# A change to a kernel

A Trainium2 kernel in raw Bass. Each change is traced through the code before it is run; then its result is given, and at the end why.

## The inputs

From the reference program:

~~~python
kernel_name = 'mk_gnn_resnorm_d4_gnn_r8_9682b7'
~~~

The reference program's inputs, by name, type and shape:

~~~text
x: float32 [12500, 128]
src: int32 [200000]
dst: int32 [200000]
L0_gnn_Wl1: float32 [128, 128]
L0_gnn_bl1: float32 [128]
L0_gnn_Wr1: float32 [128, 128]
L0_gnn_br1: float32 [128]
L0_gnn_att1: float32 [128]
L0_gnn_bias1: float32 [128]
L0_gnn_Wl2: float32 [128, 128]
L0_gnn_bl2: float32 [128]
L0_gnn_Wr2: float32 [128, 128]
L0_gnn_br2: float32 [128]
L0_gnn_att2: float32 [128]
L0_gnn_bias2: float32 [128]
L1_gnn_w_weight: float32 [128, 128]
L1_gnn_w_bias: float32 [128]
L1_gnn_a_weight: float32 [256]
L1_gnn_a_bias: float32 [1]
L1_gnn_trans_weight: float32 [128, 256]
L1_gnn_trans_bias: float32 [128]
L1_gnn_ln_gamma: float32 [128]
L1_gnn_ln_beta: float32 [128]
L2_gnn_W1: float32 [1, 256]
L2_gnn_b1: float32 [1]
L2_gnn_W2: float32 [128, 128]
L2_gnn_b2: float32 [128]
L2_gnn_w_ih: float32 [384, 128]
L2_gnn_w_hh: float32 [384, 128]
L2_gnn_b_ih: float32 [384]
L2_gnn_b_hh: float32 [384]
L3_gnn_W_src: float32 [128, 128]
L3_gnn_W_dst: float32 [128, 128]
L3_gnn_attn: float32 [8, 16]
L3_gnn_W_out: float32 [128, 128]
L3_gnn_b_out: float32 [128]
L3_gnn_gamma: float32 [128]
L3_gnn_beta: float32 [128]
~~~

## The kernel

This version passes the check below. Parts that the changes do not touch are left out, as marked.

~~~python
from contextlib import ExitStack
import concourse.bass as bass
from concourse import mybir
F32 = mybir.dt.float32
BF16 = mybir.dt.bfloat16
I32 = mybir.dt.int32
ALU = mybir.AluOpType
ACT = mybir.ActivationFunctionType
AX = mybir.AxisListType
P = 128
NEG = -1.0e30
SLOPE = 0.2
LN_EPS = 1e-5
G = 16
U = 4
PEEL = 2 * U
CH = 4
NCH = G // CH
LEAD = 10
AW = 136
XW = 130
NSUM = 4
NBB = 7
HALVES = ((0, 4), (4, NBB))
def view(ap, free):
    return bass.AP(ap.tensor, ap.offset, [tuple(ap.ap[0])] + [tuple(f) for f in free])
# ... lines 27 to 31 left out
    def slot(self, lag=0, slots=U):
# ... lines 33 to 37 left out
        self.sem, self.each, self.base = sem, each, base
    def at(self, it, k=0, lag=0):
        if isinstance(it, int):
            it = Turn(it)
        value = self.base + self.each * (it.n - lag) + k + 1
        if it.j is None:
            return (self.sem, value) if it.n >= lag else None
        return self.sem, it.j * (self.each * U) + value
# ... lines 46 to 48 left out
    def sem(self, it, lag=0):
        n = it if isinstance(it, int) else it.n
        return self.sems[(n - lag) % len(self.sems)]
    def at(self, it, lag=0):
        if isinstance(it, int):
            it = Turn(it)
        value = self.base + self.gain * ((it.n - lag) // len(self.sems) + 1)
        if it.j is None:
            return (self.sem(it, lag), value) if it.n >= lag else None
        return self.sem(it, lag), it.j * self.gain + value
# ... lines 59 to 61 left out
    def sem(self, name):
        if name not in self.sems:
            self.sems[name], self.spent[name] = self.new(name), 0
        return self.sems[name]
    def events(self, name, each, n):
        sem = self.sem(name)
# ... lines 68 to 79 left out
        self.sem, self.n = sem, 0
    def did(self, ins):
        ins.then_inc(self.sem, 1)
        self.n += 1
        return self.so_far()
    def so_far(self):
        return (self.sem, self.n) if self.n else None
class On:
    def __init__(self, eng, anchor):
        self.eng, self.anchor = eng, anchor
    def wait_ge(self, point):
        if point is not None:
            self.eng.wait_ge(*point)
    def hold_ge(self, point):
        if point is not None:
            self.eng.wait_ge(*point)
            if not isinstance(point[1], int):
                self.eng.sem_inc(self.anchor, 1)
# ... lines 98 to 105 left out
def build(nc, a, out):
    N = a["x"].shape[0]
    T = a["src"].shape[0]
    NB = -(-N // P)
# ... lines 110 to 112 left out
    NG = S // G
    assert T == S and NG % U == 0 and NB % NBB == 0
    GC = P // G
    NBT = NB // NBB
# ... lines 117 to 129 left out
    gather_b = dram("gather_b", (NB * P, P))
# ... lines 131 to 134 left out
    with ExitStack() as ctx:
        counts = Counts(lambda name: ctx.enter_context(nc.semaphore(name)))
        anchor = counts.sem("wait_anchor")
        def sb(name, shape, dt=F32):
            return ctx.enter_context(nc.sbuf_tensor(name, shape, dt))
        bank = [ctx.enter_context(nc.psum_tensor(f"bank{n}", [P, 512], F32)) for n in range(8)]
# ... lines 141 to 145 left out
        minus_half = sb("minus_half", [P, NBB])
        agg = sb("agg", [P, NB, AW])
# ... lines 148 to 161 left out
        att = sb("att", [P, P])
        logit = sb("logit", [P, P])
# ... lines 164 to 179 left out
        stats = sb("stats", [P, NBB, 6])
        moments = sb("moments", [P, NBB, 2])
        rstd = sb("rstd", [P, 2, NBB])
        norm_in = sb("norm_in", [P, 2, 2 * NBB])
        norm_by = sb("norm_by", [P, 2, 2 * NBB])
        recip = sb("recip", [P, 8 * NBB])
        col3 = sb("col3", [P, 3 * SC])
        tcoli = sb("tcoli", [P, SC], I32)
        hT_own = sb("hT", [P, NBB * P])
# ... lines 189 to 193 left out
        tile3 = lambda n: node_tile(n).rearrange("p (b f) -> p b f", b=NBB)
        flat3 = lambda x: x[:, :, :].rearrange("p a b -> p (a b)")
        hT = [hT_own, flat3(oh_t)[:, 0:NBB * P]]
        wcol = lambda n, k=1: param[:, n * P:(n + k) * P]
        bias3 = lambda n: view(wcol(n), [(0, NBB), (1, P)])
        nodes = lambda t: agg[:, t * NBB:(t + 1) * NBB, 0:P]
        def row_bcast(x, off=0, n=P):
            return bass.AP(x.tensor, x.offset + off, [(0, P), (1, n)])
        def one_col(x, off=0):
            return bass.AP(x.tensor, x.offset + off, [(1, P), (1, 1)])
        def one_value(x):
            return bass.AP(x.tensor, 0, [(0, P), (1, 1)])
        def blocks(ap2d, t):
            return ap2d[t * NBB * P:(t + 1) * NBB * P, :].rearrange("(b p) f -> p b f", p=P)
# ... lines 208 to 431 left out
            own.did(e.tensor_copy(t["lo"], t["sqi"]))
# ... lines 433 to 522 left out
            def turn(it):
                u, i = it.slot(), it.number()
                w.hold_ge(L.acc.at(it, G - 1, lag=U))
                w.hold_ge(L.tab.at(it, lag=U))
                e.dma_start(edge_sb[:, u, :], edge_tab[bass.ds(i, 1), :, :].rearrange("o p k -> (o p) k")).then_inc(L.tab.sem(it), 16)
                e.dma_start(oh_rows[0:3, u, :], onehot_tab[:, bass.ds(i * (G * P), G * P)]).then_inc(L.tab.sem(it), 16)
                e.dma_start(row_sb[0:1, u, 0:L.rw], L.row_tab[bass.ds(i, 1), :]).then_inc(L.tab.sem(it), 16)
                for hd in range(L.heads):
                    e.dma_start(step_sb[hd * G:(hd + 1) * G, u, 0:L.SW], step_tab[bass.ds(i * G, G), 0:L.SW]).then_inc(L.tab.sem(it), 16)
                if it.j is None:
                    for table, z0, z1 in L.zeroing[it.n::PEEL]:
                        e.dma_start(table[z0 * P:z1 * P, :].rearrange("(p b) f -> p (b f)", p=P), zeros[:, 0:(z1 - z0) * XW]
                                    ).then_inc(L.zeroed, 16)
# ... lines 536 to 539 left out
            def turn(it):
                u = it.slot()
                w.hold_ge(L.tab.at(it))
                for c in range(NCH):
                    w.hold_ge(L.block.at(it, c, lag=U))
                    for g in range(c * CH, (c + 1) * CH):
                        w.hold_ge(L.side.at(it, g - LEAD) if g >= LEAD else L.side.at(it, g + G - LEAD, lag=1))
                        e.indirect_dma_start(rows[:, u, g, 0:L.width], None, L.src_rows,
                                             bass.IndirectOffsetOnAxis(ap=edge_sb[:, u, g:g + 1].bitcast(I32), axis=0)
                                             ).then_inc(L.gat[c].sem(it), 16)
            turns(e, NG, 0, turn)
        def pe_edges(e, L):
            w = On(e, anchor)
            w.wait_ge(L.opened.at(0))
            RW = L.RW
# ... lines 555 to 705 left out
        def dve_edges(e, L):
# ... lines 707 to 725 left out
            def times_att(it, c):
                if not (L.vector and it.runs(0, NG)):
                    return
                x3 = lrelu[:, c % 2, :].rearrange("p (g n) -> p g n", g=CH)
# ... lines 730 to 772 left out
            def turn(it):
# ... lines 774 to 949 left out
        def sp_sources(e, S_):
            w = On(e, anchor)
            w.wait_ge(S_.open.at(0))
            def turn(it):
                u, i = it.slot(), it.number()
                w.hold_ge(S_.block.at(it, G - 1, lag=U))
                w.hold_ge(S_.same_made.at(it, G - 1, lag=U))
                w.hold_ge(S_.aim_f.at(it, lag=U))
                w.hold_ge(S_.tab.at(it, lag=U))
                e.dma_start(edge_sb[:, u, :], edge_tab[bass.ds(i, 1), :, :].rearrange("o p k -> (o p) k")).then_inc(S_.tab.sem(it), 16)
                e.dma_start(oh_rows[0:3, u, :], onehot_tab[:, bass.ds(i * (G * P), G * P)]).then_inc(S_.tab.sem(it), 16)
                e.dma_start(S_.src_rows[0:4, u, :], source_tab[:, bass.ds(i * (G * P), G * P)]).then_inc(S_.tab.sem(it), 16)
                e.dma_start(row_sb[0:1, u, 0:R1], row_tab1[bass.ds(i, 1), :]).then_inc(S_.tab.sem(it), 16)
# ... lines 963 to 967 left out
        def pool_sources(e, S_):
# ... lines 969 to 972 left out
            def turn(it):
                if not it.runs(1, NG):
                    return
                for g in range(G):
                    k = g % NSUM
                    if g % 2 == 0:
                        w.hold_ge(S_.ready.at(it, g // 2, lag=1))
                    w.hold_ge(S_.scattered(it, k, g // NSUM - G // NSUM))
                    e.indirect_dma_start(scatter_s[k], bass.IndirectOffsetOnAxis(ap=S_.target[:, it.slot(1), g:g + 1], axis=0),
                                         S_.summed[:, g % 8, :], None, compute_op=ALU.add).then_inc(S_.into[k], 16)
            turns(e, NG, 1, turn)
        def pe_sources(e, S_):
# ... lines 985 to 988 left out
            def turn(it):
# ... lines 990 to 994 left out
                for c in range(NCH):
# ... lines 996 to 1013 left out
                    if now:
                        w.wait_ge(S_.onehot_s.at(it, c))
                        w.wait_ge(S_.select.at(it, c * CH - 1) if c else S_.select.at(it, G - 1, lag=1))
                        for k in range(CH):
                            ins = e.matmul(bank[5][:, k * P:k * P + NB], S_.oh_s[:, k * P:(k + 1) * P], dst_score[:, :],
# ... lines 1019 to 1022 left out
                        for h in (2 * c, 2 * c + 1):
                            w.hold_ge(S_.onehot_t.at(it, c))
                            w.hold_ge(S_.kept.at(it, h - 2) if h >= 2 else S_.kept.at(it, h + 6, lag=1))
                            for g in (2 * h, 2 * h + 1):
                                ins = e.matmul(bank[3 + h % 2][:, (g % 2) * XW:(g % 2 + 1) * XW],
# ... lines 1028 to 1031 left out
        def act_sources(e, S_):
# ... lines 1033 to 1036 left out
            def turn(it):
# ... lines 1038 to 1068 left out
        def dve_sources(e, S_):
# ... lines 1070 to 1073 left out
            def turn(it):
# ... lines 1075 to 1103 left out
                if now:
# ... lines 1105 to 1110 left out
                    e.scalar_tensor_tensor(logit[:, 0:G], logit[:, 0:G], SLOPE, logit[:, 0:G], ALU.mult, ALU.max).then_inc(S_.leaky.sem, 1)
                    w.wait_ge(S_.leaky.at(it))
                    e.tensor_tensor(logit[:, 0:G], logit[:, 0:G], edge_sb[:, u, 2 * G:3 * G], ALU.add).then_inc(S_.masked.sem, 1)
# ... lines 1114 to 1123 left out
                    w.wait_ge(S_.aim_f.at(it))
                    for k in range(NSUM):
                        w.wait_ge(S_.scattered(it, k, -(G // NSUM) * (U - 1)))
                    e.tensor_copy(S_.target[:, u, :], S_.target_f).then_inc(S_.aim.sem, 1)
            turns(e, NG, 1, turn)
            w.wait_ge(S_.block.at(NG - 1, G - 1))
# ... lines 1130 to 1142 stand in the diff
                self.ready = ready
                used = counted.split()
                def sig(field, name, each, times):
                    return counts.events(name, each, times) if field in used else None
                self.params = counts.landing("parameters_in", 1, params, 1)
                self.x_in = counts.landing("nodes_in", 2, loads, n) if loads else None
                self.out_saved = counts.landing("table_saved", 2, 1, n) if "out_saved" in used else None
                self.res_saved = counts.landing("residual_saved", 2, stores, n) if stores else None
                self.weights_turned = sig("weights_turned", "weights_turned", weights, 1)
# ... lines 1152 to 1160 stand in the diff
                self.turned2_kept = sig("turned2_kept", "turned_after_kept", 2, n)
                self.product = sig("product", "products", 4, n)
                self.product_out = sig("product_out", "products_out", 4, n)
                self.mixed = sig("mixed", "mixed", 2 if "mixed_out" in used else 1, n)
                self.pair = sig("pair", "sums_paired", 1, n)
                self.total = sig("total", "sums_totalled", 1, n)
# ... lines 1167 to 1186 left out
            def saved(self):
                points = [self.out_saved.at(t) for t in (NBT - 2, NBT - 1)] if self.out_saved else []
                return points + ([self.res_saved.at(t) for t in (NBT - 2, NBT - 1)] if self.res_saved else [])
        chain = Chain(counts.sem("vector_chain"))
        def load_nodes(e, x3, src, t, sem):
            lo = t * NBB * P
            e.dma_start(x3[:, 0:NBB - 1, :], src[lo:lo + (NBB - 1) * P, :].rearrange("(b p) f -> p b f", p=P)).then_inc(sem, 16)
            last = lo + (NBB - 1) * P
            rem = min(P, N - last)
            e.dma_start(x3[0:rem, NBB - 1, :], src[last:last + rem, :]).then_inc(sem, 16)
        assert 0 < N - (NB - 1) * P <= P
        def turn_nodes(e, src3, first_bank, sem):
            for q, (lo, hi) in enumerate(HALVES):
                for k in range(lo, hi):
                    ins = e.transpose(bank[first_bank + q][:, (k - lo) * P:(k - lo + 1) * P], src3[:, k, :], ident[:, :])
                ins.then_inc(sem, 1)
# ... lines 1203 to 1224 stand in the diff
            w.wait_ge(own.so_far())
            marks = [own.did(e.bn_stats(stats[:, b, :], block_of(b))) for b in range(NBB)]
            for b in range(NBB):
                w.wait_ge(marks[b])
                own.did(e.bn_aggr(moments[:, b, :], stats[:, b, :]))
            w.wait_ge(own.so_far())
            w.wait_ge(free)
            e.tensor_scalar(norm_in[:, k, 0:NBB], moments[:, :, 0], -1.0, None, ALU.mult)
            e.tensor_scalar(norm_in[:, k, NBB:2 * NBB], moments[:, :, 1], LN_EPS, None, ALU.add).then_inc(D.var.sem, 1)
        def factors_and_shifts(e, var, rstd_, shift, free, k):
            w = On(e, anchor)
            w.wait_ge(var)
            w.wait_ge(free)
            e.tensor_tensor(norm_by[:, k, NBB:2 * NBB], norm_in[:, k, NBB:2 * NBB], minus_half[:, :], ALU.pow).then_inc(rstd_[0], 1)
            w.wait_ge(rstd_)
            e.tensor_tensor(norm_by[:, k, 0:NBB], norm_in[:, k, 0:NBB], norm_by[:, k, NBB:2 * NBB], ALU.mult).then_inc(shift.sem, 1)
        def normalise(e, shifted, x3, k, done, block_of=None):
            block_of = block_of or (lambda b: x3[:, b, :])
            w = On(e, anchor)
            w.wait_ge(shifted)
            for b in range(NBB):
# ... lines 1246 to 1260 stand in the diff
                    w.wait_ge(point)
                for k in range(2 * q, min(2 * q + 2, NBB)):
                    ins = e.matmul(bank[4 + q][:, (k % 2) * 2 * P:(k % 2 + 1) * 2 * P], hT_[:, k * P:(k + 1) * P], wcol(w2, 2),
                                   start=True, stop=True)
                ins.then_inc(D.product.sem, 1)
        def both_sides(e, w, D, t, stage3, b_src, b_dst):
            w.wait_ge(D.out_saved.at(t, lag=2))
            for q in range(4):
                w.wait_ge(D.product.at(t, q))
# ... lines 1270 to 1273 left out
                if b_src is None:
                    e.tensor_copy(o, src[:, :, 0, :])
                    e.tensor_copy(side, src[:, :, 1, :]).then_inc(D.product_out.sem, 1)
                else:
                    e.tensor_tensor(o, src[:, :, 0, :], view(wcol(b_src), [(0, n), (1, P)]), ALU.add)
                    e.tensor_tensor(side, src[:, :, 1, :], view(wcol(b_dst), [(0, n), (1, P)]), ALU.add).then_inc(D.product_out.sem, 1)
        node_in = lambda t: pool_rows[:, 6176 + t % 2 * NBB * P:6176 + (t % 2 + 1) * NBB * P].rearrange("p (b f) -> p b f", b=NBB)
        src_out = lambda t: flat3((lrelu, xw)[t % 2])[:, 0:NBB * P].rearrange("p (b f) -> p b f", b=NBB)
        def sp_dense0(e, D, part, t=0):
            w = On(e, anchor)
            if part == "params":
# ... lines 1285 to 1287 left out
                e.dma_start(wcol(2), row_bcast(a["L0_gnn_bl1"])).then_inc(sem, 16)
                e.dma_start(wcol(3), row_bcast(a["L0_gnn_br1"])).then_inc(sem, 16)
                e.dma_start(att[:, :], row_bcast(a["L0_gnn_att1"])).then_inc(sem, 16)
            if part == "A":
                w.wait_ge(D.turned.at(t, 1, lag=2))
                if t == NBT - 1:
                    w.wait_ge(D.zeroed.at(0))
                load_nodes(e, node_in(t), a["x"], t, D.x_in.sem(t))
            if part == "D":
                w.wait_ge(D.product_out.at(t, 3))
                e.dma_start(blocks(gather_a, t), src_out(t)).then_inc(D.out_saved.sem(t), 16)
        def pe_dense0(e, D, part, t):
            w = On(e, anchor)
            if part == "B":
                w.wait_ge(D.params.at(0))
                w.wait_ge(D.x_in.at(t))
                w.wait_ge(D.turned_kept.at(t, 1, lag=1))
                turn_nodes(e, node_in(t), 2, D.turned.sem)
# ... lines 1306 to 1322 stand in the diff
                w.wait_ge(D.turned.at(t, 1, lag=2))
                e.memset(node_in(t)[:, NBB - 1, :], 0.0).then_inc(D.zeroed.sem, 1)
# ... lines 1325 to 1374 stand in the diff
            e.dma_start(a12[:, 1:2], one_col(a["L1_gnn_a_weight"], P)).then_inc(sem, 16)
# ... lines 1376 to 1404 stand in the diff
                        ins = e.matmul(bank[4][:, 2 * k:2 * k + 2], hT[t % 2][:, k * P:(k + 1) * P], vsb, start=True, stop=True)
# ... lines 1406 to 1419 stand in the diff
            e.tensor_tensor(s12, s12, wb, ALU.mult).then_inc(D.started.sem, 1)
            w.wait_ge(D.weights_turned.at(0, 0))
            e.tensor_copy(vsb, bank[0][:, 0:2])
# ... lines 1423 to 1444 stand in the diff
                    e.tensor_copy(agg[:, t * NBB:(t + 1) * NBB, P], ps[:, :, 1]).then_inc(D.score_out.sem, 1)
        aggT = oh_e[:, :, :].rearrange("p a b -> p (a b)")[:, 0:NBB * P]
        def sums3(t, k):
            return pool_rows[:, (t % 2 * NSUM + k) * NBB * XW:(t % 2 * NSUM + k + 1) * NBB * XW]
        def mean3(t):
            flat = (flat3(lrelu), flat3(xw), flat3(oh_t), pool_rows[:, 2 * NSUM * NBB * XW:])[t % 4]
# ... lines 1451 to 1515 left out
        def pe_dense3(e, D):
# ... lines 1517 to 1522 left out
            for r, means, first, second, products in rounds3():
# ... lines 1524 to 1532 left out
                if products:
                    w.wait_ge(D.turned2_kept.at(t, 1))
                    w.wait_ge(D.score_out.at(t, lag=1))
                    for q, (lo, hi) in enumerate(HALVES):
                        e.matmul(bank[6 + q][:, 0:(hi - lo) * P], ones_rows[0:65, :], bias_row(1, hi - lo), start=True, stop=False)
                        for k in range(lo, hi):
                            ins = e.matmul(bank[6 + q][:, (k - lo) * P:(k - lo + 1) * P], hT_out[:, k * P:(k + 1) * P], wcol(5),
                                           start=False, stop=k == hi - 1)
                    for k in range(NBB):
                        ins = e.matmul(scores3[:, 2 * k:2 * k + 2], hT_out[:, k * P:(k + 1) * P], wcol(7)[:, 0:2], start=True, stop=True)
                    ins.then_inc(D.score.sem, 1)
                if means:
# ... lines 1545 to 1548 left out
                    for q, (lo, hi) in enumerate(HALVES):
                        e.matmul(bank[4 + q][:, 0:(hi - lo) * P], ones_rows[0:65, :], bias_row(0, hi - lo), start=True, stop=False)
                        for k in range(lo, hi):
                            o = bank[4 + q][:, (k - lo) * P:(k - lo + 1) * P]
                            e.matmul(o, hT_own[:, k * P:(k + 1) * P], wcol(0), start=False, stop=False)
                            ins = e.matmul(o, aggT[:, k * P:(k + 1) * P], wcol(1), start=False, stop=k == hi - 1)
                    ins.then_inc(D.mixed.sem, 1)
        def act_dense3(e, D):
# ... lines 1557 to 1560 left out
            for r, means, first, second, products in rounds3():
                t = r - 3
                if means:
# ... lines 1564 to 1567 left out
                    for b in range(NBB):
                        ins = e.activation(mean3(r)[:, b, :], s3[:, b, 0:P], ACT.Identity, scale=recip3(r)[:, b:b + 1])
# ... lines 1570 to 1593 left out
        def dve_dense3(e, D):
            w, own = On(e, anchor), chain
            def total(t):
                s = [sums3(t, k) for k in range(NSUM)]
                den = s[0].rearrange("p (b f) -> p b f", b=NBB)[:, :, P + 1]
# ... lines 1599 to 1619 left out
            for r, means, first, second, products in rounds3():
# ... lines 1621 to 1625 left out
                if second:
                    t, a3 = r - 2, mean3(r - 2)
# ... lines 1628 to 1690 left out
        def pe_dense4(e, D):
            w = On(e, anchor)
            def turn(t):
                w.wait_ge(D.x_in.at(t))
                w.wait_ge(D.turned2_kept.at(t, 1, lag=3))
                w.wait_ge(D.turned_kept.at(t, 1, lag=1))
                turn_nodes(e, node_x(t), 0, D.turned.sem)
                w.wait_ge(D.entered.at(t))
                w.wait_ge(D.turned_kept.at(t, 3, lag=1))
                turn_nodes(e, nodes(t), 2, D.turned.sem)
# ... lines 1701 to 1728 left out
        def act_dense4(e, D):
            w = On(e, anchor)
            def halves_of_elu(t):
                w.wait_ge(D.started.at(0))
                w.wait_ge(D.entered.at(t, lag=1))
                for b in range(NBB):
                    ins = e.activation(exp3[:, b, :], nodes(t)[:, b, :], ACT.Relu, scale=minus_recip[:, t * NBB + b:t * NBB + b + 1])
# ... lines 1736 to 1784 left out
        def dve_dense4(e, D):
            w, own = On(e, anchor), chain
            def enter(t):
                w.wait_ge(D.first_done.at(t))
                own.did(e.tensor_tensor(nodes(t), nodes(t), exp3, ALU.add))
                w.wait_ge(own.so_far())
                w.wait_ge(D.kept.at(t))
                e.scalar_tensor_tensor(nodes(t), nodes(t), -1.0, kept3, ALU.add, ALU.add).then_inc(D.entered.sem, 1)
# ... lines 1793 to 1813 left out
            for r in range(NBT + 1):
# ... lines 1815 to 1828 left out
                if r < NBT:
                    marks = []
                    for k in range(NBB + 1):
# ... lines 1832 to 1835 left out
                        if k:
                            w.wait_ge(marks[k - 1])
                            e.scalar_tensor_tensor(tmp3[:, k - 1, :], tmp3[:, k - 1, :], 0.5, gates_of(k - 1)[:, 0:P],
                                                   ALU.mult, ALU.add).then_inc(D.gate_out.sem, 1)
                if r:
                    t = r - 1
                    for q in range(4):
                        n = min(2, NBB - 2 * q)
                        w.wait_ge(D.product.at(t, q))
                        e.tensor_copy(dst_side[:, t * NBB + 2 * q:t * NBB + 2 * q + n, :], view(bank[4 + q][:, P:], [(2 * P, n), (1, P)])
                                      ).then_inc(D.side_out.sem, 1)
        HW8 = P // 8
        node5 = lambda t: tile3(t % 3)
        biased5 = lambda t: tile3(3 + t % 2)
        mean5 = lambda t: tile3(5 + t % 2)
        turned5 = lambda t: (hT_own, flat3(lrelu))[t % 2]
        recip5 = flat3(oh_t)[:, 0:8 * NB]
# ... lines 1853 to 1864 stand in the diff
                e.dma_start(node5(t), blocks(res[1], t)).then_inc(D.x_in.sem(t), 16)
            load(0)
            load(1)
            load(2)
            for t in range(NBT):
                if t + 3 < NBT:
                    load(t + 3)
                lo = t * NBB * P
                last = lo + (NBB - 1) * P
                rem = min(P, N - last)
                w.wait_ge(D.normed.at(t))
                e.dma_start(out[lo:last, :].rearrange("(b p) f -> p b f", p=P), nodes(t)[:, 0:NBB - 1, :]).then_inc(D.res_saved.sem(t), 16)
                e.dma_start(out[last:last + rem, :], nodes(t)[0:rem, NBB - 1, :]).then_inc(D.res_saved.sem(t), 16)
            for t in (NBT - 2, NBT - 1):
                w.wait_ge(D.res_saved.at(t))
        def pool_dense5(e, D):
            w = On(e, anchor)
            def with_biases(t):
                w.wait_ge(D.params.at(0))
# ... lines 1884 to 1898 left out
        def pe_dense5(e, D):
            w = On(e, anchor)
            w.wait_ge(D.params.at(0))
            for t in range(NBT):
# ... lines 1903 to 1906 left out
                for q, (lo, hi) in enumerate(HALVES):
                    w.wait_ge(D.mixed_out.at(t, q, lag=2))
                    for k in range(lo, hi):
                        ins = e.matmul(bank[4 + 2 * (t % 2) + q][:, (k - lo) * P:(k - lo + 1) * P], turned5(t)[:, k * P:(k + 1) * P], wcol(0),
# ... lines 1911 to 1927 left out
        def dve_dense5(e, D):
            w, own = On(e, anchor), chain
            def enter(t):
                w.wait_ge(D.turned.at(t, 1, lag=2))
                e.tensor_tensor(mean5(t).rearrange("p b (h d) -> p (b h) d", h=8),
                                view(agg[:, t * NBB, :], [(AW, NBB), (HW8 + 1, 8), (1, HW8)]),
                                view(recip5[:, t * NBB * 8:], [(8, NBB), (1, 8), (0, HW8)]), ALU.mult).then_inc(D.entered.sem, 1)
# ... lines 1935 to 1943 left out
            for r in range(1, NBT + 2):
                if r <= NBT:
                    t = r - 1
                    w.wait_ge(D.kept.at(t))
                    for q, (lo, hi) in enumerate(HALVES):
                        w.wait_ge(D.mixed.at(t, q))
                        e.tensor_tensor(nodes(t)[:, lo:hi, :], view(bank[4 + 2 * (t % 2) + q][:, :], [(P, hi - lo), (1, P)]),
                                        biased5(t)[:, lo:hi, :], ALU.add).then_inc(D.mixed_out.sem, 1)
# ... lines 1952 to 1955 left out
                if r >= 2:
                    t = r - 2
                    w.wait_ge(D.normed1.at(t))
                    own.did(e.tensor_tensor(nodes(t), nodes(t), bias3(2), ALU.mult))
                    w.wait_ge(own.so_far())
                    e.tensor_tensor(nodes(t), nodes(t), node5(t), ALU.add).then_inc(D.used.sem, 1)
                    w.wait_ge(D.used.at(t))
                    node_statistics(e, w, D, nodes(t), 1, D.shift.at(0, norm_at(D, r - 1, 1)) if r > 2 else None)
# ... lines 1964 to 1977 stand in the diff
                   + [(sem, 16 * (G // NSUM) * NG) for sem in S1.into],
                   "out_saved weights_turned weights_kept weights_made entered turned turned_kept turned2 turned2_kept mixed kept shift normed1 normed "
                   "used score score_out pair total", weights=3)
        D3.free = D2.score_out.at(NBT - 1)
        E2 = Edges(gather_s2, 1, False, D3.saved())
        D4 = Dense(11, 1, 1, 1, 2, [E2.acc.at(NG - 1, G - 1)],
                   "out_saved weights_turned weights_kept weights_made started entered turned turned_kept turned2 turned2_kept product product_out "
# ... lines 1985 to 1990 stand in the diff
            sp_prep(e, D0)
            sp_edges(e, E0)
            sp_dense1(e, D1)
            sp_edges(e, E1)
            sp_dense2(e, D2)
# ... lines 1996 to 2002 left out
        def _(e):
# ... lines 2004 to 2009 left out
            pool_dense3(e, D3)
            pool_edges(e, E2)
            pool_dense4(e, D4)
            pool_edges(e, E3)
            pool_dense5(e, D5)
# ... lines 2015 to 2023 stand in the diff
            act_dense3(e, D3)
            act_edges(e, E2)
            act_dense4(e, D4)
            act_edges(e, E3)
            act_dense5(e, D5)
# ... lines 2029 to 2087 left out
~~~

## The check

Each version is built for the chip and then run in the instruction-level simulator with its race detector on. The run must end, and the outputs must be finite and agree with the reference within bounds. A version can fail by a data race, a semaphore race, a deadlock, NaN or inf, wrong values, a read of memory that it has not written, or a refusal by the build. The simulator fills memory that was never written with NaN and refuses most reads of bytes that still belong to an earlier tile.

## Change 1, to the kernel above

~~~diff
--- before.py
+++ after.py
@@ -1130,13 +1130,6 @@
             w.wait_ge(S_.same_made.at(NG - 1, G - 1))
             for k in range(NSUM):
                 e.wait_ge(S_.into[k], 16 * (G // NSUM) * NG)
-        def staggered():
-            yield "A", 0
-            yield "B", 0
-            for t in range(1, NBT + 1):
-                for part, b in (("A", t), ("C", t - 1), ("B", t), ("D", t - 1)):
-                    if b < NBT:
-                        yield part, b
         class Dense:
             def __init__(self, params, loads, stores, norms, halves, ready, counted, weights=0):
                 n = NBT
@@ -1152,9 +1145,9 @@
                 self.weights_kept = sig("weights_kept", "weights_kept", weights, 1)
                 self.weights_made = sig("weights_made", "weights_made", 1, 1)
                 self.started = sig("started", "vector_started", 1, 1)
+                self.divided = sig("divided", "reciprocals_made", 1, 1)
                 self.zeroed = sig("zeroed", "padding_zeroed", 1, 1)
                 self.entered = sig("entered", "nodes_ready", 1, n)
-                self.relu = sig("relu", "relu_done", 1, n)
                 self.turned = sig("turned", "nodes_turned", 2 * halves, n)
                 self.turned_kept = sig("turned_kept", "turned_kept", 2 * halves, n)
                 self.turned2 = sig("turned2", "nodes_turned_after", 2, n)
@@ -1203,22 +1196,6 @@
         def keep_half(e, dst, first_bank, q, sem):
             lo, hi = HALVES[q]
             e.copy(dst[:, lo * P:hi * P], bank[first_bank + q][:, 0:(hi - lo) * P]).then_inc(sem, 1)
-        def layer_norm(e, w, D, x3, t, k=0):
-            own = chain
-            w.wait_ge(own.so_far())
-            marks = [own.did(e.bn_stats(stats[:, b, :], x3[:, b, :])) for b in range(NBB)]
-            for b in range(NBB):
-                w.wait_ge(marks[b])
-                own.did(e.bn_aggr(moments[:, b, :], stats[:, b, :]))
-            w.wait_ge(own.so_far())
-            e.tensor_scalar(rstd[:, 0, :], moments[:, :, 1], LN_EPS, None, ALU.add).then_inc(D.var.sem, 1)
-            w.wait_ge(D.rstd.at(t, k))
-            for b in range(NBB):
-                own.did(e.tensor_scalar(x3[:, b, :], x3[:, b, :], moments[:, b, 0:1], rstd[:, 1, b:b + 1], ALU.subtract, ALU.mult))
-        def deviations(e, D, t, k=0):
-            w = On(e, anchor)
-            w.wait_ge(D.var.at(t, k))
-            e.tensor_tensor(rstd[:, 1, :], rstd[:, 0, :], minus_half[:, :], ALU.pow).then_inc(D.rstd.sem, 1)
         def node_statistics(e, w, D, x3, k, free, block_of=None):
             block_of = block_of or (lambda b: x3[:, b, :])
             own = chain
@@ -1246,15 +1223,6 @@
                 ins = e.activation(x3[:, b, :], block_of(b), ACT.Identity, bias=norm_by[:, k, b:b + 1],
                                    scale=norm_by[:, k, NBB + b:NBB + b + 1])
             ins.then_inc(done.sem, 1)
-        def weighted_mean(e, w, a3, den, eps, guard=None, sums=None):
-            own = chain
-            w.wait_ge(own.so_far())
-            own.did(e.tensor_scalar(recip[:, 0:NBB], den, eps, None, ALU.add) if guard is None else
-                    e.tensor_scalar(recip[:, 0:NBB], den, guard, None, ALU.max))
-            w.wait_ge(own.so_far())
-            own.did(e.reciprocal(recip[:, 0:NBB], recip[:, 0:NBB]))
-            w.wait_ge(own.so_far())
-            own.did(e.tensor_tensor(a3, a3 if sums is None else sums, view(recip[:, :], [(1, NBB), (0, P)]), ALU.mult))
         def project(e, w, D, t, w2, hT_, waits):
             for q in range(4):
                 for point in waits(q):
@@ -1306,17 +1274,13 @@
             if part == "D":
                 w.wait_ge(D.turned_kept.at(t, 1))
                 project(e, w, D, t, 0, hT[t % 2], lambda q: [D.product_out.at(t, q, lag=1)])
-        def act_two_turned(e, D, first_bank):
-            w = On(e, anchor)
-            for part, t in staggered():
-                if part == "A" and D.relus:
-                    w.wait_ge(D.entered.at(t))
-                    e.activation(nodes(t), nodes(t), ACT.Relu).then_inc(D.relu.sem, 1)
-                if part == "B":
-                    w.wait_ge(D.product.at(t, 3, lag=2))
-                    for q in (0, 1):
-                        w.wait_ge(D.turned.at(t, q))
-                        keep_half(e, hT[t % 2], first_bank(t), q, D.turned_kept.sem)
+        def act_dense0(e, D):
+            w = On(e, anchor)
+            for t in range(NBT):
+                w.wait_ge(D.product.at(t, 3, lag=2))
+                for q in (0, 1):
+                    w.wait_ge(D.turned.at(t, q))
+                    keep_half(e, hT[t % 2], 2, q, D.turned_kept.sem)
         def dve_dense0(e, D, part, t):
             w = On(e, anchor)
             if part == "A":
@@ -1325,50 +1289,72 @@
             if part == "D":
                 w.wait_ge(D.params.at(0))
                 both_sides(e, w, D, t, src_out(t), 2, 3)
+        recip_nodes = logit[:, 0:NB]
         def sp_dense1(e, D):
             w = On(e, anchor)
             sem = D.params.sem(0)
-            for point in D.ready:
+            for point in D.free:
                 w.wait_ge(point)
             e.dma_start(wcol(0), a["L0_gnn_Wl2"]).then_inc(sem, 16)
             e.dma_start(wcol(1), a["L0_gnn_Wr2"]).then_inc(sem, 16)
             e.dma_start(wcol(2), row_bcast(a["L0_gnn_bl2"])).then_inc(sem, 16)
             e.dma_start(wcol(3), row_bcast(a["L0_gnn_br2"])).then_inc(sem, 16)
-            e.dma_start(wcol(4), row_bcast(a["L0_gnn_bias1"])).then_inc(sem, 16)
-            e.dma_start(att[:, :], row_bcast(a["L0_gnn_att2"])).then_inc(sem, 16)
-            for part, t in staggered():
-                if part == "D":
-                    w.wait_ge(D.product_out.at(t, 3))
-                    e.dma_start(blocks(gather_b, t), tile3(2 + t % 2)).then_inc(D.out_saved.sem(t), 16)
+            e.dma_start(wcol(4)[:, 0:1], one_col(a["L0_gnn_bias1"])).then_inc(sem, 16)
+            for point in D.ready:
+                w.wait_ge(point)
+            e.dma_start(att[:, :], row_bcast(a["L0_gnn_att2"])).then_inc(D.att_in, 16)
+            for t in range(NBT):
+                w.wait_ge(D.product_out.at(t, 3))
+                e.dma_start(blocks(gather_b, t), tile3(2 + t % 2)).then_inc(D.out_saved.sem(t), 16)
         def pe_dense1(e, D):
             w = On(e, anchor)
-            for part, t in staggered():
-                if part == "B":
-                    w.wait_ge(D.params.at(0))
-                    w.wait_ge(D.relu.at(t))
-                    w.wait_ge(D.turned_kept.at(t, 1, lag=2))
-                    turn_nodes(e, nodes(t), 2 * (t % 2), D.turned.sem)
-                if part == "D":
-                    w.wait_ge(D.turned_kept.at(t, 1))
-                    project(e, w, D, t, 0, hT[t % 2], lambda q: [D.product_out.at(t, q, lag=1)])
+            w.wait_ge(D.params.at(0))
+            def turn(t):
+                w.wait_ge(D.entered.at(t))
+                w.wait_ge(D.turned_kept.at(t, 1, lag=2))
+                turn_nodes(e, nodes(t), 2 * (t % 2), D.turned.sem)
+            turn(0)
+            for t in range(NBT):
+                if t + 1 < NBT:
+                    turn(t + 1)
+                w.wait_ge(D.turned_kept.at(t, 1))
+                project(e, w, D, t, 0, hT[t % 2], lambda q: [D.product_out.at(t, q, lag=1)])
+        def act_dense1(e, D):
+            w = On(e, anchor)
+            w.wait_ge(D.params.at(0))
+            for t in range(NBT):
+                w.wait_ge(D.product.at(t, 3, lag=2))
+                for q, (lo, hi) in enumerate(HALVES):
+                    w.wait_ge(D.turned.at(t, q))
+                    e.activation(hT[t % 2][:, lo * P:hi * P], bank[2 * (t % 2) + q][:, 0:(hi - lo) * P], ACT.Relu, bias=wcol(4)[:, 0:1]
+                                 ).then_inc(D.turned_kept.sem, 1)
+        def reciprocals(e, w, eps):
+            own = chain
+            w.wait_ge(own.so_far())
+            own.did(e.tensor_scalar(recip_nodes, agg[:, :, P + 1], eps, None, ALU.add))
+            w.wait_ge(own.so_far())
+            return own.did(e.reciprocal(recip_nodes, recip_nodes))
         def dve_dense1(e, D):
             w = On(e, anchor)
-            for part, t in staggered():
-                if part == "A":
-                    weighted_mean(e, w, nodes(t), agg[:, t * NBB:(t + 1) * NBB, P + 1], 1e-16)
-                    w.wait_ge(chain.so_far())
-                    w.wait_ge(D.params.at(0))
-                    e.tensor_tensor(nodes(t), nodes(t), bias3(4), ALU.add).then_inc(D.entered.sem, 1)
-                if part == "D":
-                    both_sides(e, w, D, t, tile3(2 + t % 2), 2, 3)
+            def enter(t):
+                e.tensor_tensor(nodes(t), nodes(t), view(recip_nodes[:, t * NBB:], [(1, NBB), (0, P)]), ALU.mult).then_inc(D.entered.sem, 1)
+            w.wait_ge(reciprocals(e, w, 1e-16))
+            w.wait_ge(D.params.at(0))
+            enter(0)
+            enter(1)
+            for t in range(NBT):
+                if t + 2 < NBT:
+                    enter(t + 2)
+                both_sides(e, w, D, t, tile3(2 + t % 2), 2, 3)
         wsb, a12, vsb, wb = wcol(0), wcol(1)[:, 0:2], wcol(1)[:, 4:6], wcol(1)[:, 8:9]
         s12, cvec, abias = wcol(1)[:, 9:10], wcol(1)[:, 10:11], wcol(1)[:, 11:12]
         NBZ = NB + 1
         ZEROS = [(scatter_s[k], z0, min(z0 + 6, NBZ)) for k in range(NSUM) for z0 in range(0, NBZ, 6)]
+        node2 = lambda t: tile3(t % 3)
         def sp_dense2(e, D):
             w = On(e, anchor)
             sem = D.params.sem(0)
-            for point in D.ready:
+            for point in D.free:
                 w.wait_ge(point)
             e.dma_start(wsb, a["L1_gnn_w_weight"]).then_inc(sem, 16)
             e.dma_start(a12[:, 0:1], one_col(a["L1_gnn_a_weight"])).then_inc(sem, 16)
@@ -1376,29 +1362,43 @@
             e.dma_start(wb, one_col(a["L1_gnn_w_bias"])).then_inc(sem, 16)
             e.dma_start(abias, one_value(a["L1_gnn_a_bias"])).then_inc(sem, 16)
             e.dma_start(wcol(2), row_bcast(a["L0_gnn_bias2"])).then_inc(sem, 16)
-            for part, t in staggered():
-                if part == "A":
-                    w.wait_ge(D.used.at(t, lag=2))
-                    if t == NBT - 1:
-                        w.wait_ge(D.zeroed.at(0))
-                    load_nodes(e, tile3(t % 2), a["x"], t, D.x_in.sem(t))
+            for point in D.ready:
+                w.wait_ge(point)
+            for t in range(NBT):
+                w.wait_ge(D.used.at(t, lag=3))
+                w.wait_ge(D.kept.at(t, lag=2))
+                if t == NBT - 1:
+                    w.wait_ge(D.zeroed.at(0))
+                load_nodes(e, node2(t), a["x"], t, D.x_in.sem(t))
             e.dma_start(att[:, :], a["c_tril"]).then_inc(D.order_in, 16)
         def pool_dense2(e, D):
-            for part, t in staggered():
-                if part == "A":
-                    deviations(e, D, t)
+            w = On(e, anchor)
+            def with_bias(t):
+                w.wait_ge(D.x_in.at(t))
+                e.tensor_tensor(node2(t), node2(t), bias3(2), ALU.add).then_inc(D.kept.sem, 1)
+            w.wait_ge(D.params.at(0))
+            with_bias(0)
+            with_bias(1)
+            for t in range(NBT):
+                factors_and_shifts(e, D.var.at(t), D.rstd.at(t), D.shift, D.normed.at(t, lag=1), 0)
+                if t + 2 < NBT:
+                    with_bias(t + 2)
         def pe_dense2(e, D):
             w = On(e, anchor)
             w.wait_ge(D.params.at(0))
+            for point in D.ready:
+                w.wait_ge(point)
             e.matmul(bank[0][:, 0:2], wsb, a12, start=True, stop=True).then_inc(D.weights_turned.sem, 1)
             w.wait_ge(D.started.at(0))
             e.matmul(bank[1][:, 0:1], ones[:, :], s12, start=True, stop=True).then_inc(D.weights_turned.sem, 1)
             w.wait_ge(D.weights_made.at(0))
-            for part, t in staggered():
-                if part == "D":
-                    w.wait_ge(D.normed.at(t))
-                    w.wait_ge(D.turned_kept.at(t, 1, lag=2))
-                    turn_nodes(e, nodes(t), 2 * (t % 2), D.turned.sem)
+            for r in range(NBT + 1):
+                if r < NBT:
+                    w.wait_ge(D.normed.at(r))
+                    w.wait_ge(D.turned_kept.at(r, 1, lag=2))
+                    turn_nodes(e, nodes(r), 2 * (r % 2), D.turned.sem)
+                if r:
+                    t = r - 1
                     w.wait_ge(D.turned_kept.at(t, 1))
                     w.wait_ge(D.score_out.at(t, lag=1))
                     for k in range(NBB):
@@ -1406,14 +1406,28 @@
                     ins.then_inc(D.score.sem, 1)
         def act_dense2(e, D):
             w = On(e, anchor)
-            for part, t in staggered():
-                if part == "D":
+            def mean(t):
+                w.wait_ge(D.divided.at(0))
+                for b in range(NBB):
+                    ins = e.activation(nodes(t)[:, b, :], nodes(t)[:, b, :], ACT.Identity, scale=recip_nodes[:, t * NBB + b:t * NBB + b + 1])
+                ins.then_inc(D.entered.sem, 1)
+            mean(0)
+            mean(1)
+            for r in range(NBT + 1):
+                if r:
+                    t = r - 1
                     w.wait_ge(D.score.at(t, lag=2))
                     for q in (0, 1):
                         w.wait_ge(D.turned.at(t, q))
                         keep_half(e, hT[t % 2], 2 * (t % 2), q, D.turned_kept.sem)
+                if r + 2 < NBT:
+                    mean(r + 2)
+                if r < NBT:
+                    normalise(e, D.shift.at(r), nodes(r), 0, D.normed)
         def dve_dense2(e, D):
             w, own = On(e, anchor), chain
+            w.wait_ge(reciprocals(e, w, 1e-16))
+            e.memset(agg[:, :, P + 1:P + 2], 1.0).then_inc(D.divided.sem, 1)
             w.wait_ge(D.params.at(0))
             own.did(e.tensor_tensor(s12, a12[:, 0:1], a12[:, 1:2], ALU.add))
             w.wait_ge(own.so_far())
@@ -1423,22 +1437,17 @@
             w.wait_ge(D.weights_turned.at(0, 1))
             e.tensor_tensor(cvec, bank[1][:, 0:1], abias, ALU.add).then_inc(D.weights_made.sem, 1)
             w.wait_ge(D.weights_made.at(0))
-            for part, t in staggered():
-                if part == "A":
-                    x3, a3 = tile3(t % 2), nodes(t)
-                    if t == NBT - 1:
-                        w.wait_ge(D.used.at(t, lag=2))
-                        e.memset(x3[:, NBB - 1, :], 0.0).then_inc(D.zeroed.sem, 1)
-                    weighted_mean(e, w, a3, agg[:, t * NBB:(t + 1) * NBB, P + 1], 1e-16)
-                    w.wait_ge(own.so_far())
-                    own.did(e.tensor_tensor(a3, a3, bias3(2), ALU.add))
-                    w.wait_ge(own.so_far())
-                    w.wait_ge(D.x_in.at(t))
-                    e.tensor_tensor(a3, a3, x3, ALU.add).then_inc(D.used.sem, 1)
-                    w.wait_ge(D.used.at(t))
-                    layer_norm(e, w, D, a3, t)
-                    e.memset(agg[:, t * NBB:(t + 1) * NBB, P + 1:P + 2], 1.0).then_inc(D.normed.sem, 1)
-                if part == "D":
+            for r in range(NBT + 2):
+                if r < NBT:
+                    w.wait_ge(D.entered.at(r))
+                    w.wait_ge(D.kept.at(r))
+                    e.tensor_tensor(nodes(r), nodes(r), node2(r), ALU.add).then_inc(D.used.sem, 1)
+                    w.wait_ge(D.used.at(r))
+                    if r == NBT - 4:
+                        e.memset(node2(NBT - 1)[:, NBB - 1, :], 0.0).then_inc(D.zeroed.sem, 1)
+                    node_statistics(e, w, D, nodes(r), 0, D.shift.at(r, lag=1))
+                if r >= 2:
+                    t = r - 2
                     w.wait_ge(D.score.at(t))
                     ps = bank[4][:, 0:2 * NBB].rearrange("p (k s) -> p k s", s=2)
                     e.tensor_scalar(dst_score[:, t * NBB:(t + 1) * NBB], ps[:, :, 0], cvec, None, ALU.add)
@@ -1853,12 +1862,14 @@
         def sp_dense5(e, D):
             w = On(e, anchor)
             sem = D.params.sem(0)
-            for point in D.ready:
+            for point in D.free:
                 w.wait_ge(point)
             e.dma_start(wcol(0), a["L3_gnn_W_out"]).then_inc(sem, 16)
             e.dma_start(wcol(1), row_bcast(a["L3_gnn_b_out"])).then_inc(sem, 16)
             e.dma_start(wcol(2), row_bcast(a["L3_gnn_gamma"])).then_inc(sem, 16)
             e.dma_start(wcol(3), row_bcast(a["L3_gnn_beta"])).then_inc(sem, 16)
+            for point in D.ready:
+                w.wait_ge(point)
             def load(t):
                 w.wait_ge(D.used.at(t, lag=3))
                 w.wait_ge(D.kept.at(t, lag=2))
@@ -1964,14 +1975,14 @@
         prep_saved = [step_saved.at(SC - 2), step_saved.at(SC - 1), onehot_saved.at(SC - 2), onehot_saved.at(SC - 1),
                       source_saved.at(SC - 2), source_saved.at(SC - 1), (edge_saved, 16), (row_saved, 16 * 2), (ones_in_rows, 1)]
         D0 = Dense(5, 2, 0, 0, 1, [], "out_saved zeroed turned turned_kept product product_out")
-        D0.relus = False
         E0 = Edges(gather_a, 1, True, D0.saved() + prep_saved)
-        D1 = Dense(6, 0, 0, 0, 1, [E0.acc.at(NG - 1, G - 1)], "out_saved entered relu turned turned_kept product product_out")
-        D1.relus = True
-        E1 = Edges(gather_b, 1, True, D1.saved())
+        D1 = Dense(5, 0, 0, 0, 1, [E0.acc.at(NG - 1, G - 1)], "out_saved entered turned turned_kept product product_out")
+        D1.free, D1.att_in = [D0.product_out.at(NBT - 1, 3)], counts.sem("slopes_in")
+        E1 = Edges(gather_b, 1, True, D1.saved() + [(D1.att_in, 16)])
         E1.zeroing, E1.zeroed = ZEROS, counts.sem("sums_zeroed")
         D2 = Dense(6, 2, 0, 1, 1, [E1.acc.at(NG - 1, G - 1)],
-                   "weights_turned weights_made zeroed turned turned_kept started normed used score score_out", weights=2)
+                   "weights_turned weights_made zeroed entered turned turned_kept started divided kept shift normed used score score_out", weights=2)
+        D2.free = [D1.product_out.at(NBT - 1, 3)]
         D2.order_in = counts.sem("order_in")
         S1 = Sources(E1.acc.at(NG - 1, G - 1), [D2.score_out.at(NBT - 1), (E1.zeroed, 16 * len(ZEROS)), (D2.order_in, 16)])
         D3 = Dense(10, NSUM, 1, 2, 2, [S1.block.at(NG - 1, G - 1), S1.same_made.at(NG - 1, G - 1)]
@@ -1985,6 +1996,7 @@
                    "side_out gate gate_out rz kept shift first first_done third_done normed used", weights=6)
         E3 = Edges(gather_c, 8, True, D4.saved())
         D5 = Dense(4, 1, 2, 2, 1, [E3.acc.at(NG - 1, G - 1)], "entered turned turned_kept mixed mixed_out first kept shift normed1 normed used")
+        D5.free = [D4.product_out.at(NBT - 1, 3)]
         block = ctx.enter_context(nc.Block())
         @block.sync
         def _(e):
@@ -2015,9 +2027,9 @@
         @block.scalar
         def _(e):
             act_prep(e)
-            act_two_turned(e, D0, lambda t: 2)
+            act_dense0(e, D0)
             act_edges(e, E0)
-            act_two_turned(e, D1, lambda t: 2 * (t % 2))
+            act_dense1(e, D1)
             act_edges(e, E1)
             act_dense2(e, D2)
             act_sources(e, S1)
~~~

### Trace

1. Hunks in order.
   - `staggered`, `layer_norm`, `deviations` and `weighted_mean` are removed.
   - `Dense` gains `divided` and loses `relu`.
   - `act_dense0` replaces `act_two_turned` for D0.
   - `recip_nodes = logit[:, 0:NB]` is new.
   - D1: parameters load after `D.free`, `att` moves to its own semaphore, bias and Relu move to the PSUM evacuation.
   - D2: three `node2` tiles, means on ACT, x plus bias on Pool, statistics on DVE, normalise on ACT.
   - D5: weights load after `D.free`, and `D.ready` is waited on afterwards.
   - Constructors: D1 params 6 to 5, new `free` and `att_in`, changed signal lists.

2. Landing counts. D1 puts wcol 0, 1, 2, 3 and `wcol(4)[:, 0:1]` on `sem`, five for `Dense(5, ...)`; `att` goes on `D1.att_in`, 16. E1 now has `D1.saved() + [(D1.att_in, 16)]`. D2: wsb, two a12 columns, wb, abias, wcol(2) make 6. D5 has 4. The counts agree.

3. Does an early load overwrite weights still in use? D1's `free` is D0's last `product_out`. D0's matmuls on wcol(0..1) precede `product`, and the DVE bias reads of wcol(2..3) are at or before the incrementing instruction. D2's `free` is D1's last `product_out`: PE is done with wcol(0..1) and DVE with wcol(2). ACT's bias in wcol(4) is read before the products and D2 does not write it. `att` is read in edge phases, and its load stands behind `D.ready`. D5 waits for D4's last `product_out`; the D4 and edge-phase readers of `param` are left out in part, and no printed edge line reads it.

4. `params` no longer implies `ready`. Who relied on that in D1?
   - DVE: the removed `weighted_mean` already read agg before the `params` wait, after only the chain, so DVE's order after E0 did not come from `params`.
   - PE writes banks only after `entered`, which DVE increments after E0.
   - ACT writes hT after `turned`, and `both_sides` follows `product`. Both descend from `entered`.
   - In D2, PE waits `D.ready` itself before `bank[0]`; SP waits it before `load_nodes`; Pool touches node2 after `x_in`.
   - In D5 the loads remain after ready. Pool's body there is left out beyond the `params` wait.

5. `logit` as reciprocal storage: `recip_nodes` is [P, NB] in a [P, 128] buffer, and `bank[5][:, k * P:k * P + NB]` already presumes NB at most 128. DVE writes it after its E0 or E1 work. The add is waited for before `reciprocal`, and the returned mark is waited for before `enter`. In D1 only DVE reads it. In D2 ACT reads it after `divided`; DVE writes `logit[:, 0:G]` in the sources phase after passing `entered.at(NBT-1)`. Its uses are closed off on both sides.

6. D1 arithmetic and order. `turn_nodes` puts features on partitions, so a [P, 1] bias from `one_col` adds per feature. The Trainium skill gives ACTIVATE as `func(scale * in + bias)`, so Relu(mean + bias) is right, from PSUM to SBUF.
   - PE: turn(0) in banks 0/1; t=0: turn(1) in 2/3, project(0); t=1: turn(2) waits turned_kept(0,1), project(1).
   - ACT t=2 waits `product.at(2, 3, lag=2)`, product(0,3), before refilling hT[0].
   - DVE: enter 0, 1, 2, both_sides(0).
   - Last trip: no further turn, and project(NBT-1) has its kept half. No cycle.

7. D2 column P+1: DVE's add reads it, is waited for, then the memset to 1.0 runs and increments `divided`. ACT's mean writes only columns 0:P. The old per-tile memset gave the same final ones.

8. D2 tile reuse. load(0), load(1); load(2) waits kept(0); load(3) waits used(0) and kept(1). Slot t%3 is freed by used(t-3). The kept(t-2) wait keeps an earlier same-parity load from being in flight. Pool's `with_bias(t)` follows x_in(t), and DVE's add waits for both `entered.at(r)` and `kept.at(r)`.

9. The zeroing. At r = NBT-4 DVE has waited used(NBT-4), then clears block 6 of node2(NBT-1), whose slot is the same modulo 3. SP's last load waits used(NBT-4) and zeroed. Would fewer than four tiles hang it? Then `zeroed` never comes. NBT's number is not printed; the new loop plainly supposes four or more, and the dense-3 code cycles four mean buffers. This remains a small residue.

10. D2 cycle test.
    - DVE r=0: entered(0), kept(0), stats, var(0). Pool: factors(0), shift(0), with_bias(2).
    - ACT: mean 0, 1, 2, normalise(0), then keep(0), mean(3), normalise(1).
    - PE r=0 turn(0); r=1 needs normed(1), which needs keep(0) and shift(1). The latter comes from DVE r=1, before any score wait. Then score(0).
    - DVE r=2: stats(2) first, then score(0). PE r=2 needs normed(2), then score_out(0), both reachable.
    - Middle r: ACT's keep(t) waits score(t-2), issued in PE trip t-1. Pool's factors(t) wait normed(t-1).
    - with_bias(NBT-1) at Pool's t=NBT-3 needs the zeroing of DVE r=NBT-4, which precedes that trip's statistics.
    - Last: PE r=NBT, ACT keep(NBT-1), DVE r=NBT+1. No circle.

11. `norm_in` is rewritten after shift(r-1), the second of Pool's in-order reads. `norm_by` is rewritten after normed(t-1). PE's first transposes into banks 0/1 follow `weights_made`, which comes after DVE read both. ACT's in-place normalise follows shift, which follows DVE's `bn_stats` of the same nodes.

12. Signals and names. `entered`, `divided`, `kept`, `shift`, `normed`, `used` are in D2's list, and D4 uses `kept.at(t)` once per tile in the same form. The definitions of var, rstd and shift are left out; D2 has norms=1. No printed line still calls a removed helper. Pool operands here are all SBUF.

13. The riskiest new access is ACT's in-place mean on agg beside DVE's add and memset, closed by `divided` and `w.wait_ge(D.entered.at(r))`. Next come the early weight loads, closed by the `product_out` waits. No fault is found in the printed lines; what remains rests on NBT and left-out users of `param`. The forecast is that it passes.

Verdict before the run: it passes the check (chance of passing: 82 in 100).

### Result

The version passed the check. It also gave the right result on a Trainium2 chip.

## Why change 1 passed

A near version failed with a semaphore race:

~~~text
SemaphoreRace: Pool (I-3882) waits for semaphore $133 nodes_in0 >= 256, which can be met by SP (I-680) (incremented it to 240), SP (I-681) (incremented it to 256) and also by SP (I-684) (incremented it to 272), SP (I-685) (incremented it to 288): on hardware the wait may pass after either.
~~~

From that version to this one (the hunks that bear on the fault; 7 others are left out):

~~~diff
--- before.py
+++ after.py
@@ -1398,4 +1367,5 @@
             for t in range(NBT):
                 w.wait_ge(D.used.at(t, lag=3))
+                w.wait_ge(D.kept.at(t, lag=2))
                 if t == NBT - 1:
                     w.wait_ge(D.zeroed.at(0))
~~~

The easiest place to break is `nodes_in`. D2 now rotates three tiles through `node2`, but the near version's message names `nodes_in0`, and the printed `sem(self, it, lag=0)` picks by turn modulo the number of semaphores. `load_nodes` issues two DMAs of 16, so a tile is 32. In the message I-680 and I-681 bring 240 and 256, and I-684 and I-685 bring 272 and 288: likely tiles t and t+2 on one semaphore, with t+1 on the other.

In the near version load t+2 waited only for `D.used.at(t, lag=3)`, that is used(t-1). That says tile t-1 has landed, and nothing about tile t. Both loads could be in flight, so Pool's wait for 256 could be met by increments of the later load. This version adds `w.wait_ge(D.kept.at(t, lag=2))`: load t+2 follows kept(t), which Pool increments only after `w.wait_ge(D.x_in.at(t))`. All 32 of tile t have then arrived.

The rule comes from the message; the Trainium skill's DMA page gives the same hazard for two DMAs in flight sharing a semaphore, and says it was observed on trn2. The near version itself was not run on a chip so far as is shown. This version did run there and gave the right result. The seven other hunks that differ between the two versions are not printed.

The trace in hindsight. Step 8 decided it: "The kept(t-2) wait keeps an earlier same-parity load from being in flight" is what the near version lacked. Step 13 ranked the in-place mean on `agg` as the riskiest access, though the near version broke on the landing semaphore. Step 9's doubt is settled: with fewer than four tiles `r == NBT - 4` would never hold and SP would wait for `zeroed` for ever, so NBT is at least 4. Steps 3, 4 and 12 rested in part on left-out lines, namely other users of `param`, Pool's D5 body and the definitions of `var`, `rstd` and `shift`; the pass shows no fault there.

To carry over. When a load loop gains buffers and each load is waited for by its own count, check that its landing semaphores still have at most one load in flight each: the wait before load t+2 must imply that load t, on the same semaphore, has fully landed, not only that its buffer slot is free.
